# A change to a kernel

A Trainium2 kernel in raw Bass. Each change is traced through the code before it is run; then its result is given, and at the end why.

## The inputs

From the reference program:

~~~python
kernel_name = 'mk_sandwich_d1_jaxref_r8_4e9f6f'
~~~

The reference program's inputs, by name, type and shape:

~~~text
L0_attn_x: float32 [8, 256, 256]
L0_attn_w_down_q: float32 [192, 256]
L0_attn_b_down_q: float32 [192]
L0_attn_w_up_q: float32 [256, 192]
L0_attn_b_up_q: float32 [256]
L0_attn_w_down_kv: float32 [64, 256]
L0_attn_b_down_kv: float32 [64]
L0_attn_w_up_k: float32 [256, 64]
L0_attn_b_up_k: float32 [256]
L0_attn_w_up_v: float32 [256, 64]
L0_attn_b_up_v: float32 [256]
L0_attn_wq_r: float32 [256, 192]
L0_attn_bq_r: float32 [256]
L0_attn_wk_r: float32 [256, 64]
L0_attn_bk_r: float32 [256]
L0_attn_wo: float32 [256, 256]
L0_attn_bo: float32 [256]
L0_ffn_router_w: float32 [8, 256]
L0_ffn_gate_up_proj: float32 [8, 256, 1024]
L0_ffn_down_proj: float32 [8, 512, 256]
L0_ffn_shared_gate_w: float32 [256, 512]
L0_ffn_shared_up_w: float32 [256, 512]
L0_ffn_shared_down_w: float32 [512, 256]
~~~

## The kernel

This version passes the check below. Parts that the changes do not touch are left out, as marked.

~~~python
from contextlib import ExitStack
import numpy as np
import concourse.bass as bass
from concourse import mybir
F32 = mybir.dt.float32
BF16 = mybir.dt.bfloat16
I32 = mybir.dt.int32
ALU = mybir.AluOpType
ACT = mybir.ActivationFunctionType
AX = mybir.AxisListType
ds = bass.ds
P = 128
B, S, D = 8, 256, 256
NH, HD = 16, 16
DQ, DKV = 192, 64
E, I = 8, 512
NT = B * S // P
TB = S // P
KT = D // P
NR = NT + E - 1
HALF = NT // 2
EPS = 1e-5
SCALE = 1.0 / float(np.sqrt(HD))
NPART = 3
K_SLOTS = (0, 0, 0, 1, 1, 2)
Q_SLOTS = (0, 1, 2, 0, 1, 0)
NSLOT = len(K_SLOTS)
ROWS = NSLOT * HD
MROWS = ROWS + NPART
HT = P // HD
WLEN = KT * 2 * I + (I // P) * D
C_ID, C_TRI, C_COS, C_SIN = 0, 128, 256, 512
C_DESC, C_TILE, C_LE, C_NUM = 768, 776, 792, 856
C_END = C_NUM + NR
def head_minor(a):
    return np.moveaxis(a.reshape(*a.shape[:-1], -1, HT, HD), -1, -2).reshape(a.shape)
# ... lines 37 to 53 left out
    t[:, C_NUM:C_NUM + NR] = np.arange(NR)
    return t
def program(nc, x, const, w_down, w_q, w_kv, w_out, w_router, bias_col, bias_v, bias_o,
            gate_up, down, sh_gate, sh_up, sh_down, out):
    x_tok = nc.dram_tensor("x_tok", [NT * P, D], F32, kind="Internal").ap()
    x_exp = nc.dram_tensor("x_exp", [NR * P, D], F32, kind="Internal").ap()
    y_tok = nc.dram_tensor("y_tok", [NT * P, D], F32, kind="Internal").ap()
    y_exp = nc.dram_tensor("y_exp", [NR * P, D], F32, kind="Internal").ap()
    with ExitStack() as ctx:
        def sb(name, shape, dt=F32):
            return ctx.enter_context(nc.sbuf_tensor(name, shape, dt))
        def sem(name):
            return ctx.enter_context(nc.semaphore(name))
        wall = sb("wall", [P, E + 1, WLEN])
        x_sb = sb("x_sb", [P, NT, D])
# ... lines 69 to 104 left out
        stats = {n: sb(f"stats_{n}", [P, TB, 6]) for n in ("in", "at", "ff")}
        mv = {n: sb(f"mv_{n}", [P, TB, 2]) for n in ("in", "at", "ff")}
        mv2 = sb("mv2", [P, NT, 2])
        var = {n: sb(f"var_{n}", [P, TB]) for n in ("in", "at", "ff")}
# ... lines 109 to 127 left out
        pos_i = sb("pos_i", [P, NT], I32)
        pos_cur = sb("pos_cur", [P, 2], I32)
        ffn = stacks[:, :, :, :, :].rearrange("p a b h c -> p (a b h c)").bitcast(F32)
        xl = ffn[:, 0:512].rearrange("p (n c) -> p n c", n=2)
        xT = ffn[:, 512:768]
        sg = ffn[:, 1024:1536]
        hid = ffn[:, 1536:2048]
        hT = ffn[:, 2048:2560]
        ys = ffn[:, 2560:3072].rearrange("p (n c) -> p n c", n=2)
        routed = ffn[:, 3072:3584].rearrange("p (n c) -> p n c", n=2)
        shared = ffn[:, 3584:4096].rearrange("p (n c) -> p n c", n=2)
        z_sb = ffn[:, 4096:4608].rearrange("p (n c) -> p n c", n=2)
        mv_f = ffn[:, 4608:4612].rearrange("p (n c) -> p n c", n=2)
        rstd_f = ffn[:, 4612:4614]
        xr = pv[:, :].rearrange("p (n c) -> p n c", n=NT)
        bank = [ctx.enter_context(nc.psum_tensor(f"bank{i}", [P, 512], F32)) for i in range(8)]
        st_bank, sm_bank, av_bank, w0, w1, w2 = bank[0:2], bank[2:4], bank[4], bank[5], bank[6], bank[7]
        def two(t):
            return t[:, :].rearrange("p (a c) -> p a c", a=2)
        names = """passed x0_in x_in attn_w const_in
            xn_ready xnT_ps xnT_sb ct_ps ct_sb k0_ps q0_ps kr_sb qr_sb k_swap q_swap k_mul q_mul k_rot
            q_rot k0_done q0_done qk1_ps qk1_sb v_ps v_ready kh qh k_res q_res km qm kl ql stacked
            sm_ps sm_max m_parts mT_ps mT_sb m_rows0 m_rows1 st_ready exp_done av_done o_copied
            avT_ps rec_ready a_ready aT_ps aT_sb wo_ps y_ready yn_ready x1_ready mv2_kept xn2_ready xn2_out
            xn2T_ps xn2T_sb rt_ps logits_sb setup_pool setup_dve bias_sum id_ready
            in_stats in_aggr in_var in_rstd at_stats at_aggr at_var at_rstd
            ff_stats ff_aggr ff_var ff_rstd out_stats out_aggr out_var out_rstd
            w_in w67_in zeroed
            rt rt_exp oh_ready rank_ps pos_ready xr_ready scattered0
            xl_in0 xl_in1 xT_ps xT_sb g_ps u_ps sg_sb h_sb hT_ps hT_sb y_ps ys_sb y_out0 y_out1
            idx_ready gathered0 gathered1 sh_in0 sh_in1 z_ready zn_ready fin_ready out_done0 out_done1""".split()
        sm = {n: sem(n) for n in names}
        def counted(value):
            return not isinstance(value, int) or value > 0
        block = ctx.enter_context(nc.Block())
        STEPS = {h: [] for h in range(NH)}
        for h, step in ((0, "A_xnT"), (1, "m1_here"), (1, "A_ct"), (2, "A_k0"), (3, "A_q0"), (4, "A_qk1"), (5, "A_v"),
# ... lines 165 to 167 left out
        SM_AT = {9: (0, 2), 10: (2, 4), 11: (4, 6), 12: (6, 8), 13: (8, 11), 14: (11, 14), 15: (14, 16)}
        def run_slot(b, par, head, steps, first=False, last=False):
            for h in range(NH):
# ... lines 171 to 181 left out
                if h in SM_AT and not last:
                    for u in range(*SM_AT[h]):
                        steps["SM"](b + 1, 1 - par, u)
        def run_attention(eng, head, steps, tail):
            for step in ("A_xnT", "A_ct", "A_k0", "A_q0", "A_qk1", "A_v"):
                steps[step](0, 0)
# ... lines 188 to 198 left out
            tail()
        def nothing(*_):
            return None
        ALL = ("A_xnT", "A_ct", "A_k0", "A_q0", "A_qk1", "A_v", "D_avT0", "D_avT1", "D_aT", "D_wo",
               "D_xn2T", "D_router", "m", "SM")
        LAST = NT + NR - 1
        R0, B0 = HALF, HALF + NR
        def rows_of(tensors, seq, kind):
            n = {"A": seq, "R": seq - R0, "B": seq + HALF - B0}[kind]
            return tensors[kind == "R"][ds(P * n, P), :]
        def run_ffn(eng, front, body, final=nothing):
            front(0, 0, 0, "A")
            for c in range(2):
                body(c, 0, c, "A", "A")
            with eng.Fori(1, (HALF - 2) // 2) as i:
                for c in range(2):
                    body(2 * i + c, i, c, "A", "A")
            for s in (HALF - 2, HALF - 1):
                body(s, s // 2, s % 2, "A", "A" if s < HALF - 1 else "R")
            with eng.Fori(0, (NR - 1) // 2) as i:
                for c in range(2):
                    body(2 * i + R0 + c, i + R0 // 2, c, "R", "R")
            body(B0 - 1, (B0 - 1) // 2, (B0 - 1) % 2, "R", "B")
            for c in range(2):
                body(B0 + c, (B0 + c) // 2, (B0 + c) % 2, "B", "B")
                final(c, 0, c)
            with eng.Fori(1, (HALF - 2) // 2) as i:
                for c in range(2):
                    body(2 * i + B0 + c, i + (B0 + c) // 2, (B0 + c) % 2, "B", "B")
                    final(2 * i + c, i, c)
            body(LAST - 1, (LAST - 1) // 2, (LAST - 1) % 2, "B", "B")
            final(HALF - 2, (HALF - 2) // 2, 0)
            body(LAST, LAST // 2, LAST % 2, "B", None)
            final(HALF - 1, (HALF - 1) // 2, 1)
            with eng.Fori(0, (NT - HALF) // 2) as i:
                for c in range(2):
                    final(2 * i + HALF + c, i + HALF // 2, c)
        @block.sync
        def _(sp):
            x_t = x.rearrange("(n p) d -> p n d", p=P)
            sp.dma_start(x_sb[:, 0:TB, :], x_t[:, 0:TB, :]).then_inc(sm["x0_in"], 16)
            sp.dma_start(cst[:, :], const).then_inc(sm["const_in"], 16)
            loads = ((wd_sb[:, :, :], w_down.rearrange("(k p) n -> p k n", p=P)),
# ... lines 242 to 249 left out
            for dst, src in loads:
                sp.dma_start(dst, src).then_inc(sm["attn_w"], 16)
            sp.dma_start(x_sb[:, TB:NT, :], x_t[:, TB:NT, :]).then_inc(sm["x_in"], 16)
            def stack(b, par):
                if counted(NH * (b - 1)):
                    sp.wait_ge(sm["st_ready"], NH * (b - 1))
                    sp.sem_inc(sm["passed"], 1)
# ... lines 257 to 268 left out
            def m_rows(b, par, half):
                sp.wait_ge(sm["mT_sb"], 2 * b + half + 1)
                sp.dma_start(stacks[ROWS:MROWS, par, 0, 8 * half:8 * half + 8, :],
                             mT[:, :]).then_inc(sm[f"m_rows{half}"], 16)
            def xn2_store(b, par):
                sp.wait_ge(sm["xn2_ready"], TB * (b + 1))
                sp.dma_start(x_tok[ds(S * b, S), :].rearrange("(t p) d -> p t d", p=P),
                             xn2[:, :, :]).then_inc(sm["xn2_out"], 16)
            def weights(e, sig="w_in"):
                one = wall[:, ds(e, 1), :].rearrange("p e w -> p (e w)")
                sp.dma_start(one[:, 0:KT * 2 * I].rearrange("p (k f) -> p k f", k=KT),
                             gate_up[ds(D * e, D), :].rearrange("(k p) f -> p k f", p=P)
                             ).then_inc(sm[sig], 16)
                sp.dma_start(one[:, KT * 2 * I:WLEN].rearrange("p (k n) -> p k n", n=D),
                             down[ds(I * e, I), :].rearrange("(k p) n -> p k n", p=P)
                             ).then_inc(sm[sig], 16)
            def head(b, par, h, first):
                if h == NH - 1 and first:
                    sp.wait_ge(sm["setup_pool"], 1)
                    sp.dma_start(x_exp.rearrange("(n p) d -> p n d", p=P),
                                 zero[:, :].unsqueeze(1).to_broadcast([P, NR, D])).then_inc(sm["zeroed"], 16)
                if h == NH - 2:
                    if isinstance(b, int) and b == B - 1:
# ... lines 292 to 304 left out
            def tail():
                xn2_store(B - 1, 1)
                sp.wait_ge(sm["rt_ps"], B)
                sp.wait_ge(sm["xn2_out"], 16 * B)
                for e in (E - 2, E - 1):
                    weights(e, "w67_in")
            run_attention(sp, head, steps, tail)
            sp.wait_ge(sm["xn2_out"], 16 * B)
            def load(seq, n, p, kind):
                if counted(seq - 1):
                    sp.wait_ge(sm["xT_ps"], seq - 1)
                if kind == "R" and isinstance(seq, int) and seq == R0:
                    sp.wait_ge(sm["scattered0"], 16 * NT)
                sp.dma_start(xl[:, p, :], rows_of((x_tok, x_exp), seq, kind)).then_inc(sm[f"xl_in{p}"], 16)
            def body(seq, n, p, kind, then):
                if then:
                    load(seq + 1, n + p, 1 - p, then)
            def final(j, n, p):
                if counted(j - 1):
                    sp.wait_ge(sm["z_ready"], j - 1)
                sp.dma_start(shared[:, p, :], y_tok[ds(P * j, P), :]).then_inc(sm[f"sh_in{p}"], 16)
                sp.wait_ge(sm["fin_ready"], j + 1)
                sp.dma_start(out[ds(P * j, P), :], z_sb[:, p, :]).then_inc(sm[f"out_done{p}"], 16)
            def final_gated(j, n, p):
                if isinstance(j, int) and j == HALF - 1:
                    final(j, n, p)
                    if counted(16 * ((LAST + 2) // 2)):
                        sp.wait_ge(sm["y_out0"], 16 * ((LAST + 2) // 2))
                    sp.wait_ge(sm["y_out1"], 16 * ((LAST + 1) // 2))
                else:
                    final(j, n, p)
            run_ffn(sp, load, body, final_gated)
            sp.wait_ge(sm["out_done0"], 16 * NT // 2)
            sp.wait_ge(sm["out_done1"], 16 * NT // 2)
        @block.gpsimd
        def _(pool):
            pool.memset(zero[:, :], 0.0).then_inc(sm["setup_pool"], 1)
            pool.memset(neg_half[:, :], -0.5).then_inc(sm["setup_pool"], 1)
            pool.wait_ge(sm["setup_pool"], 2)
            def power(name, count, out_ap, in_ap, n):
                if counted(count):
                    pool.wait_ge(sm[f"{name}_var"], count)
                pool.tensor_tensor(out_ap, in_ap, neg_half[:, 0:1].to_broadcast([P, n]), ALU.pow
                                   ).then_inc(sm[f"{name}_rstd"], 1)
            def rotate(k, b):
                pool.wait_ge(sm[f"{k}_swap"], b + 1)
                pool.tensor_tensor(yr[k][:, :], yr[k][:, :], cst[:, C_COS:C_COS + S],
                                   ALU.mult).then_inc(sm[f"{k}_mul"], 1)
                pool.tensor_tensor(swp[k][:, :], swp[k][:, :], cst[:, C_SIN:C_SIN + S],
                                   ALU.mult).then_inc(sm[f"{k}_mul"], 1)
                pool.wait_ge(sm[f"{k}_mul"], 2 * b + 2)
                pool.tensor_tensor(yr[k][:, :], yr[k][:, :], swp[k][:, :], ALU.add
                                   ).then_inc(sm[f"{k}_rot"], 1)
            def split(k, b):
                pool.wait_ge(sm[f"{k}h"], b + 1)
                pool.tensor_tensor(full[k], full[k], parts[k][:, 0, :, :], ALU.subtract
                                   ).then_inc(sm[f"{k}_res"], 1)
                pool.wait_ge(sm[f"{k}m"], b + 1)
                pool.tensor_tensor(parts[k][:, 2, :, :], full[k], parts[k][:, 1, :, :], ALU.subtract
                                   ).then_inc(sm[f"{k}l"], 1)
# ... lines 365 to 368 left out
            def splits(b, par):
                split("k", b)
                split("q", b)
            steps["A_v"] = splits
            def d_wo(b, par):
                power("at", b + 1, rstd["at"][:, :], var["at"][:, :], TB)
                pool.wait_ge(sm["yn_ready"], TB * (b + 1))
                tile = x_sb[:, ds(TB * b, TB), :]
                pool.tensor_tensor(tile, tile, y_sb[:, :, :], ALU.add).then_inc(sm["x1_ready"], 1)
            steps["D_wo"] = d_wo
            steps["D_xn2T"] = lambda b, par: power("ff", b + 1, rstd2[:, ds(TB * b, TB)], var["ff"][:, :], TB)
            def tail():
                d_wo(B - 1, 1)
                steps["D_xn2T"](B - 1, 1)
            run_attention(pool, nothing, steps, tail)
            pool.wait_ge(sm["pos_ready"], 1)
            pool.wait_ge(sm["zeroed"], 16)
            for j in range(NT):
                pool.wait_ge(sm["xr_ready"], j + 1)
                pool.indirect_dma_start(
                    out=x_exp, out_offset=bass.IndirectOffsetOnAxis(ap=pos_i[:, j:j + 1], axis=0),
                    in_=xr[:, j, :], in_offset=None).then_inc(sm["scattered0"], 16)
            def final(j, n, p):
                if not (isinstance(n, int) and n == 0):
                    if counted(16 * n):
                        pool.wait_ge(sm[f"gathered{p}"], 16 * n)
                pool.tensor_copy(pos_cur[:, p:p + 1], pos_i[:, ds(j, 1)]).then_inc(sm["idx_ready"], 1)
                pool.wait_ge(sm["idx_ready"], j + 1)
                pool.sem_inc(sm["passed"], 1)
                if counted(j - 1):
                    pool.wait_ge(sm["z_ready"], j - 1)
                    pool.sem_inc(sm["passed"], 1)
                pool.indirect_dma_start(
                    out=routed[:, p, :], out_offset=None, in_=y_exp,
                    in_offset=bass.IndirectOffsetOnAxis(ap=pos_cur[:, p:p + 1], axis=0)).then_inc(sm[f"gathered{p}"], 16)
                pool.wait_ge(sm[f"gathered{p}"], 16 * (n + 1))
                pool.wait_ge(sm[f"sh_in{p}"], 16 * (n + 1))
                if counted(16 * n):
                    pool.wait_ge(sm[f"out_done{p}"], 16 * n)
                pool.tensor_tensor(z_sb[:, p, :], routed[:, p, :], shared[:, p, :], ALU.add
                                   ).then_inc(sm["z_ready"], 1)
                power("out", j + 1, rstd_f[:, p:p + 1], var["in"][:, p:p + 1], 1)
                pool.wait_ge(sm["zn_ready"], j + 1)
                pool.tensor_tensor(z_sb[:, p, :], z_sb[:, p, :],
                                   x_sb[:, ds(j, 1), :].rearrange("p a c -> p (a c)"), ALU.add
                                   ).then_inc(sm["fin_ready"], 1)
            pool.wait_ge(sm["y_out0"], 16 * ((B0 + 1) // 2))
            pool.wait_ge(sm["y_out1"], 16 * (B0 // 2))
            for c in range(2):
                final(c, 0, c)
            with pool.Fori(1, NT // 2) as i:
                for c in range(2):
                    final(2 * i + c, i, c)
        @block.scalar
        def _(act):
            def xnT_copy(b, par):
                act.wait_ge(sm["xnT_ps"], b + 1)
                act.activation(xnT, two(w0), ACT.Copy).then_inc(sm["xnT_sb"], 1)
            def ct_copy(b, par):
                if isinstance(b, int) and b == 0:
                    act.wait_ge(sm["bias_sum"], 1)
                act.wait_ge(sm["ct_ps"], b + 1)
                if counted(b):
                    act.wait_ge(sm["v_ps"], b)
                for m in range(2):
                    act.activation(ctT[:, m, :], two(w1)[:, m, :], ACT.Identity, bias=bcol[:, m:m + 1]
                                   ).then_inc(sm["ct_sb"], 1)
            def rope_copy(k, bank_, col):
                def f(b, par):
                    act.wait_ge(sm[f"{k}0_ps"], b + 1)
                    if counted(b):
                        act.wait_ge(sm[f"{k}0_done"], b)
                    act.activation(yr[k][:, :], two(bank_)[:, 1, :], ACT.Identity,
                                   bias=bcol[:, col:col + 1]).then_inc(sm[f"{k}r_sb"], 1)
                return f
            def qk1_copy(b, par):
                act.wait_ge(sm["qk1_ps"], b + 1)
                if counted(b):
                    act.wait_ge(sm["kl"], b)
                if counted(b):
                    act.wait_ge(sm["ql"], b)
                act.activation(kf[:, 1, :], two(w0)[:, 1, :], ACT.Identity, bias=bcol[:, 7:8]
                               ).then_inc(sm["qk1_sb"], 1)
                act.activation(qf[:, 1, :], two(w0)[:, 0, :], ACT.Identity, bias=bcol[:, 3:4]
                               ).then_inc(sm["qk1_sb"], 1)
            def high_mid(b, par):
                act.wait_ge(sm["qk1_sb"], 2 * b + 2)
                if counted(16 * 4 * NSLOT * b):
                    act.wait_ge(sm["stacked"], 16 * 4 * NSLOT * b)
                for k in ("k", "q"):
                    act.wait_ge(sm[f"{k}0_done"], b + 1)
                    act.activation(parts[k][:, 0, :, :], full[k], ACT.Copy).then_inc(sm[f"{k}h"], 1)
                for k in ("k", "q"):
                    act.wait_ge(sm[f"{k}_res"], b + 1)
                    act.activation(parts[k][:, 1, :, :], full[k], ACT.Copy).then_inc(sm[f"{k}m"], 1)
            def mT_copy(b, par, half):
                act.wait_ge(sm["mT_ps"], 2 * b + half + 1)
                if half:
                    act.wait_ge(sm["m_rows0"], 16 * (b + 1))
                else:
                    if counted(16 * b):
                        act.wait_ge(sm["m_rows1"], 16 * b)
                act.activation(mT[:, :], w2[:, 0:P].bitcast(BF16)[0:NPART * NH // 2, :], ACT.Copy
                               ).then_inc(sm["mT_sb"], 1)
            def o_copy(b, half):
                act.wait_ge(sm["av_done"], NH * b + 8 * half + 8)
                if counted(2 * b):
                    act.wait_ge(sm["avT_ps"], 2 * b)
                act.activation(o_sb[:, 2 * half:2 * half + 2, :], two(av_bank), ACT.Copy
                               ).then_inc(sm["o_copied"], 1)
            def head(b, par, h, first):
                act.wait_ge(sm["st_ready"], NH * b + h + 1)
                if counted(NH * b + h - 3):
                    act.wait_ge(sm["av_done"], NH * b + h - 3)
                act.activation(probs[:, h % 4, :], st_bank[h % 2][:, :], ACT.Exp, scale=SCALE
                               ).then_inc(sm["exp_done"], 1)
                if h == 0 and not first:
                    o_copy(b - 1, 1)
                if h == 8:
                    o_copy(b, 0)
# ... lines 489 to 496 left out
            def aT_copy(b, par):
                act.wait_ge(sm["aT_ps"], b + 1)
                if counted(b):
                    act.wait_ge(sm["wo_ps"], b)
                act.activation(aT[:, :, :], two(w2), ACT.Copy).then_inc(sm["aT_sb"], 1)
            def xn2T_copy(b, par):
                act.wait_ge(sm["xn2T_ps"], b + 1)
                if counted(b):
                    act.wait_ge(sm["rt_ps"], b)
                act.activation(xn2T[:, :, :], two(w2), ACT.Copy).then_inc(sm["xn2T_sb"], 1)
            steps["D_aT"] = aT_copy
            steps["D_xn2T"] = xn2T_copy
            def tail():
                o_copy(B - 1, 1)
                aT_copy(B - 1, 1)
                xn2T_copy(B - 1, 1)
            run_attention(act, head, steps, tail)
            act.wait_ge(sm["rt"], 1)
            act.activation(score[:, :], lmax[:, :], ACT.Exp, scale=-1.0).then_inc(sm["rt_exp"], 1)
            def front(seq, n, p, kind):
                act.wait_ge(sm["xT_ps"], seq + 1)
                act.activation(xT, bank[0][:, 0:KT * P], ACT.Copy).then_inc(sm["xT_sb"], 1)
                act.wait_ge(sm["g_ps"], seq + 1)
                act.activation(sg, bank[1][:, :], ACT.Silu).then_inc(sm["sg_sb"], 1)
            def body(seq, n, p, kind, then):
                if then:
                    front(seq + 1, n + p, 1 - p, then)
                act.wait_ge(sm["y_ps"], seq + 1)
                if counted(16 * n):
                    act.wait_ge(sm[f"y_out{p}"], 16 * n)
                act.activation(ys[:, p, :], bank[4][:, 0:D], ACT.Copy).then_inc(sm["ys_sb"], 1)
                act.wait_ge(sm["ys_sb"], seq + 1)
                act.dma_start(rows_of((y_tok, y_exp), seq, kind), ys[:, p, :]).then_inc(sm[f"y_out{p}"], 16)
            run_ffn(act, front, body)
        @block.vector
        def _(dve):
            dve.memset(ones_bf[:, :], 1.0).then_inc(sm["setup_dve"], 1)
            for par in range(2):
                dve.memset(v_aug[:, par, :, :, HD:2 * HD], 1.0).then_inc(sm["setup_dve"], 1)
# ... lines 536 to 539 left out
            def ln_head(name, b, tiles, stat, mean_var, var_ap, n):
                for t in range(n):
                    dve.bn_stats(stat[:, t, :], tiles(t)).then_inc(sm[f"{name}_stats"], 1)
                dve.wait_ge(sm[f"{name}_stats"], n * (b + 1))
                dve.sem_inc(sm["passed"], 1)
                for t in range(n):
                    dve.bn_aggr(mean_var(t), stat[:, t, :]).then_inc(sm[f"{name}_aggr"], 1)
                dve.wait_ge(sm[f"{name}_aggr"], n * (b + 1))
            def a_norm(b, par):
                if isinstance(b, int) and b <= 1:
                    dve.wait_ge(sm["x0_in" if b == 0 else "x_in"], 16)
                tiles = lambda t: x_sb[:, ds(TB * b + t, 1), :].rearrange("p a c -> p (a c)")
                ln_head("in", b, tiles, stats["in"], lambda t: mv["in"][:, t, :], var["in"], TB)
# ... lines 553 to 557 left out
                for t in range(TB):
                    dve.tensor_scalar(xn[:, t, :], tiles(t), mv["in"][:, t, 0:1], rstd["in"][:, t:t + 1],
                                      ALU.subtract, ALU.mult).then_inc(sm["xn_ready"], 1)
            SWAP = [i ^ HT for i in range(32)]
            def swap(k, col, bank_):
                def f(b, par):
                    dve.wait_ge(sm[f"{k}r_sb"], b + 1)
                    dve.sem_inc(sm["passed"], 1)
                    dve.stream_shuffle(swp[k][:, :], yr[k][:, :], SWAP).then_inc(sm[f"{k}_swap"], 1)
                return f
            def add0(k, col, bank_):
                def f(b, par):
                    dve.wait_ge(sm[f"{k}_rot"], b + 1)
                    if counted(b):
                        dve.wait_ge(sm[f"{k}l"], b)
                    dve.scalar_tensor_tensor(full[k][:, 0, :], two(bank_)[:, 0, :], bcol[:, col:col + 1],
                                             yr[k][:, :], ALU.add, ALU.add).then_inc(sm[f"{k}0_done"], 1)
                return f
            k_swap, q_swap = swap("k", 5, w0), swap("q", 2, w1)
            k_add, q_add = add0("k", 5, w0), add0("q", 2, w1)
            def v_add(b, par):
                dve.wait_ge(sm["v_ps"], b + 1)
                if counted(NH * (b - 1)):
                    dve.wait_ge(sm["av_done"], NH * (b - 1))
                dve.tensor_tensor(v_aug[:, par, :, :, 0:HD],
                                  two(w1).rearrange("p t (h d) -> p t h d", d=HD),
                                  bv_sb[:, :].rearrange("p (h d) -> p h d", d=HD).unsqueeze(1)
                                  .to_broadcast([P, TB, NH, HD]), ALU.add).then_inc(sm["v_ready"], 1)
            def sm_max(b, par, u):
                half, qt, pair = u // 8, (u // 4) % 2, u % 4
                dve.wait_ge(sm["sm_ps"], NH * b + u + 1)
                dve.tensor_reduce(nmax[:, half, qt, 2 * pair:2 * pair + 2], two(sm_bank[u % 2]), AX.X,
                                  ALU.max, negate=True).then_inc(sm["sm_max"], 1)
# ... lines 591 to 647 left out
            def d_router(b, par):
                dve.wait_ge(sm["rt_ps"], b + 1)
                dve.tensor_copy(logits[:, ds(TB * b, TB), :],
                                w2[:, 0:TB * E].rearrange("p (t e) -> p t e", e=E)).then_inc(sm["logits_sb"], 1)
# ... lines 652 to 654 left out
            def q0_step(b, par):
                k_add(b, par)
                q_swap(b, par)
# ... lines 658 to 667 left out
            def bias_sums():
                if counted(16 * 8):
                    dve.wait_ge(sm["attn_w"], 16 * 8)
                dve.tensor_tensor(bcol[:, 3:4], bcol[:, 8:9], bcol[:, 9:10], ALU.add)
                dve.tensor_tensor(bcol[:, 7:8], bcol[:, 10:11], bcol[:, 11:12], ALU.add
                                  ).then_inc(sm["bias_sum"], 1)
            bias_sums()
            def tail():
                b = B - 1
                divide(0)(b, 1)
                divide(1)(b, 1)
                d_wo(b, 1)
                d_xn2(b, 1)
                d_router(b, 1)
            run_attention(dve, nothing, steps, tail)
            done = [0]
            def chain(ins):
                done[0] += 1
                ins.then_inc(sm["rt"], 1)
                if counted(done[0]):
                    dve.wait_ge(sm["rt"], done[0])
            def spread(ap, n):
                return ap.unsqueeze(2).to_broadcast([P, NT, n])
# ... lines 691 to 716 left out
            chain(dve.tensor_reduce(pos[:, :], work_r[:, :, :], AX.X, ALU.add))
            dve.tensor_copy(pos_i[:, :], pos[:, :]).then_inc(sm["pos_ready"], 1)
            dve.wait_ge(sm["mv2_kept"], B)
            for j in range(NT):
                dve.tensor_scalar(xr[:, j, :], x_sb[:, j, :], mv2[:, j, 0:1], gain[:, j:j + 1],
                                  ALU.subtract, ALU.mult).then_inc(sm["xr_ready"], 1)
            chain(dve.tensor_tensor(cmp_e[:, :, :], cnt[:, 2, :].unsqueeze(1).to_broadcast([P, NR, E]),
                                    cst[:, C_NUM:C_NUM + NR].unsqueeze(2).to_broadcast([P, NR, E]), ALU.is_le))
            chain(dve.tensor_reduce(eid[:, :], cmp_e[:, :, :], AX.X, ALU.add))
            chain(dve.tensor_scalar(eid[:, :], eid[:, :], float(E - 1), None, ALU.min))
            dve.tensor_copy(eid_i[:, :], eid[:, :]).then_inc(sm["pos_ready"], 1)
            def front(seq, n, p, kind):
                dve.wait_ge(sm["sg_sb"], seq + 1)
                dve.wait_ge(sm["u_ps"], seq + 1)
                dve.tensor_tensor(hid, sg, bank[2][:, :], ALU.mult).then_inc(sm["h_sb"], 1)
            def body(seq, n, p, kind, then):
                dve.wait_ge(sm["hT_ps"], seq + 1)
                dve.tensor_copy(hT, bank[3][:, :]).then_inc(sm["hT_sb"], 1)
                if then:
                    front(seq + 1, n + p, 1 - p, then)
            def final(j, n, p):
                dve.wait_ge(sm["z_ready"], j + 1)
                dve.bn_stats(stats["in"][:, p, :], z_sb[:, p, :]).then_inc(sm["out_stats"], 1)
                dve.wait_ge(sm["out_stats"], j + 1)
                dve.sem_inc(sm["passed"], 1)
                dve.bn_aggr(mv_f[:, p, :], stats["in"][:, p, :]).then_inc(sm["out_aggr"], 1)
                dve.wait_ge(sm["out_aggr"], j + 1)
                dve.tensor_scalar(var["in"][:, p:p + 1], mv_f[:, p, 1:2], EPS, None, ALU.add
                                  ).then_inc(sm["out_var"], 1)
                dve.wait_ge(sm["out_rstd"], j + 1)
                dve.tensor_scalar(z_sb[:, p, :], z_sb[:, p, :], mv_f[:, p, 0:1], rstd_f[:, p:p + 1],
                                  ALU.subtract, ALU.mult).then_inc(sm["zn_ready"], 1)
            run_ffn(dve, front, body, final)
        @block.tensor
        def _(pe):
            ident = cst[:, C_ID:C_ID + P]
            def products(out_ap, pairs):
                for n, (lhsT, rhs) in enumerate(pairs):
                    last = pe.matmul(out_ap, lhsT, rhs, start=(n == 0), stop=(n == len(pairs) - 1))
                return last
            def turn(out_ap, in_ap):
                return pe.transpose(out_ap, in_ap, ident)
            def a_xnT(b, par):
                if isinstance(b, int) and b == 0:
                    pe.wait_ge(sm["const_in"], 16)
                pe.wait_ge(sm["xn_ready"], TB * (b + 1))
                if counted(2 * b):
                    pe.wait_ge(sm["qk1_sb"], 2 * b)
                for k in range(KT):
                    for t in range(TB):
                        last = turn(two(w0)[:, k, P * t:P * t + P], xn[:, t, P * k:P * k + P])
                last.then_inc(sm["xnT_ps"], 1)
# ... lines 769 to 779 left out
            def a_k0(b, par):
                pe.wait_ge(sm["ct_sb"], 2 * b + 2)
                for r in range(2):
                    last = products(two(w0)[:, r, :], [(wkv_sb[:, D * r:D * r + P], ctT[:, 1, :])])
                last.then_inc(sm["k0_ps"], 1)
            def a_q0(b, par):
                for r in range(2):
                    last = products(two(w1)[:, r, :], [(wq_sb[:, k, D * r:D * r + P], ctT[:, k, :])
                                                       for k in range(KT)])
                last.then_inc(sm["q0_ps"], 1)
            def a_qk1(b, par):
                pe.wait_ge(sm["kr_sb"], b + 1)
                pe.wait_ge(sm["k0_done"], b + 1)
                products(two(w0)[:, 0, :], [(wq_sb[:, k, D * r + P:D * r + 2 * P], ctT[:, k, :])
                                            for k in range(KT) for r in range(2)])
                products(two(w0)[:, 1, :], [(wkv_sb[:, D * r + P:D * r + 2 * P], ctT[:, 1, :])
                                            for r in range(2)]).then_inc(sm["qk1_ps"], 1)
            def a_v(b, par):
                pe.wait_ge(sm["qr_sb"], b + 1)
                pe.wait_ge(sm["q0_done"], b + 1)
                for t in range(TB):
                    last = products(two(w1)[:, t, :], [(ctT[:, 1, P * t:P * t + P], wkv_sb[:, 2 * D:3 * D])])
                last.then_inc(sm["v_ps"], 1)
# ... lines 803 to 871 left out
            def a_turn(b, par):
                pe.wait_ge(sm["a_ready"], 2 * b + 2)
                for k in range(KT):
                    for t in range(TB):
                        last = turn(two(w2)[:, k, P * t:P * t + P], a_sb[:, t, P * k:P * k + P])
                last.then_inc(sm["aT_ps"], 1)
            def d_wo(b, par):
                pe.wait_ge(sm["aT_sb"], b + 1)
                for t in range(TB):
                    last = products(two(w2)[:, t, :], [(aT[:, k, P * t:P * t + P], wo_sb[:, k, :])
                                                       for k in range(KT)])
                last.then_inc(sm["wo_ps"], 1)
            def d_xn2T(b, par):
                pe.wait_ge(sm["xn2_ready"], TB * (b + 1))
                for k in range(KT):
                    for t in range(TB):
                        last = turn(two(w2)[:, k, P * t:P * t + P], xn2[:, t, P * k:P * k + P])
                last.then_inc(sm["xn2T_ps"], 1)
            def d_router(b, par):
                pe.wait_ge(sm["xn2T_sb"], b + 1)
                for t in range(TB):
                    last = products(w2[:, E * t:E * t + E], [(xn2T[:, k, P * t:P * t + P], wr_sb[:, k, :])
                                                             for k in range(KT)])
                last.then_inc(sm["rt_ps"], 1)
# ... lines 896 to 898 left out
            def tail():
                b = B - 1
                probs_v(b, 1, NH - 1)
                for step in ("D_avT0", "D_avT1", "D_aT", "D_wo", "D_xn2T", "D_router"):
                    steps[step](b, 1)
# ... lines 904 to 917 left out
            pe.wait_ge(sm["w_in"], 16 * (2 * (E - 2) + 3))
            def gate_up_of(kind, seq):
                if kind != "R":
                    return lambda k, r: wall[:, E, 2 * I * k + I * r:2 * I * k + I * r + I], \
                           lambda k: wall[:, E, KT * 2 * I + D * k:KT * 2 * I + D * k + D]
                e = pe.value_load(eid_i[0:1, ds(seq - R0, 1)], min_val=0, max_val=E - 1)
                flat_w = wall[:, :, :].rearrange("p e w -> p (e w)")
                return lambda k, r: flat_w[:, ds(e * WLEN + 2 * I * k + I * r, I)], \
                       lambda k: flat_w[:, ds(e * WLEN + KT * 2 * I + D * k, D)]
            def x_turn(seq, n, p, kind):
                pe.wait_ge(sm[f"xl_in{p}"], 16 * (n + 1))
                for k in range(KT):
                    last = turn(bank[0][:, P * k:P * k + P], xl[:, p, P * k:P * k + P])
                last.then_inc(sm["xT_ps"], 1)
            def gate_and_up(seq, n, p, kind):
                w, _ = gate_up_of(kind, seq)
                pe.wait_ge(sm["xT_sb"], seq + 1)
                for r, sig in ((0, "g_ps"), (1, "u_ps")):
                    products(bank[1 + r][:, :], [(xT[:, P * k:P * k + P], w(k, r)) for k in range(KT)]
                             ).then_inc(sm[sig], 1)
            def front(seq, n, p, kind):
                x_turn(seq, n, p, kind)
                gate_and_up(seq, n, p, kind)
            def body(seq, n, p, kind, then):
                if then:
                    x_turn(seq + 1, n + p, 1 - p, then)
                pe.wait_ge(sm["h_sb"], seq + 1)
                for k in range(I // P):
                    last = turn(bank[3][:, P * k:P * k + P], hid[:, P * k:P * k + P])
                last.then_inc(sm["hT_ps"], 1)
                if then == "R" and kind == "A":
                    pe.wait_ge(sm["pos_ready"], 2)
                    pe.wait_ge(sm["w67_in"], 64)
                if then:
                    gate_and_up(seq + 1, n + p, 1 - p, then)
                _, w = gate_up_of(kind, seq)
                pe.wait_ge(sm["hT_sb"], seq + 1)
                if counted(seq):
                    pe.wait_ge(sm["ys_sb"], seq)
                products(bank[4][:, 0:D], [(hT[:, P * k:P * k + P], w(k)) for k in range(I // P)]
                         ).then_inc(sm["y_ps"], 1)
            run_ffn(pe, front, body)
def kernel(**inputs):
    import concourse.bacc as bacc
    from concourse.bass_utils import run_bass_kernel_spmd
    g = {k: np.asarray(v) for k, v in inputs.items()}
    f = np.float32
    def padded(a, rows):
        return np.concatenate([np.zeros((rows, a.shape[1]), f), a], 0)
    wq = np.zeros((D, 2 * D), f)
    wq[0:DQ, 0:D] = head_minor(g["L0_attn_w_up_q"].T)
    wq[0:DQ, D:2 * D] = head_minor(g["L0_attn_wq_r"].T)
    wkv = np.concatenate([padded(head_minor(g["L0_attn_w_up_k"].T), P - DKV),
                          padded(head_minor(g["L0_attn_wk_r"].T), P - DKV),
                          padded(g["L0_attn_w_up_v"].T, P - DKV)], 1)
    col = np.zeros((P, 12), f)
    bd = np.concatenate([g["L0_attn_b_down_q"], g["L0_attn_b_down_kv"]]).reshape(2, P)
    bq, bqr, bk, bkr = (head_minor(g[f"L0_attn_{n}"]).reshape(2, P) for n in ("b_up_q", "bq_r", "b_up_k", "bk_r"))
    for c, v in ((0, bd[0]), (1, bd[1]), (2, bq[0]), (4, bqr[0]), (5, bk[0]), (6, bkr[0]),
                 (8, bq[1]), (9, bqr[1]), (10, bk[1]), (11, bkr[1])):
        col[:, c] = v
    arrays = {
        "x": g["L0_attn_x"].reshape(B * S, D),
        "const": constants(),
        "w_down": np.concatenate([g["L0_attn_w_down_q"].T, g["L0_attn_w_down_kv"].T], 1),
        "w_q": wq, "w_kv": wkv,
        "w_out": g["L0_attn_wo"].T, "w_router": g["L0_ffn_router_w"].T,
        "bias_col": col,
        "bias_v": np.zeros(0), "bias_o": np.zeros(0),
        "gate_up": g["L0_ffn_gate_up_proj"].reshape(E * D, 2 * I),
        "down": g["L0_ffn_down_proj"].reshape(E * I, D),
        "sh_gate": g["L0_ffn_shared_gate_w"], "sh_up": g["L0_ffn_shared_up_w"],
        "sh_down": g["L0_ffn_shared_down_w"],
    }
    arrays["bias_v"] = g["L0_attn_b_up_v"].reshape(1, D)
    arrays["bias_o"] = g["L0_attn_bo"].reshape(1, D)
    nc = bacc.Bacc("TRN2", target_bir_lowering=False, num_devices=1)
    aps = []
    for n in list(arrays):
        arrays[n] = np.ascontiguousarray(arrays[n])
        aps.append(nc.dram_tensor(n, list(arrays[n].shape), F32, kind="ExternalInput").ap())
    out = nc.dram_tensor("out", [B * S, D], F32, kind="ExternalOutput").ap()
    program(nc, *aps, out)
    r = run_bass_kernel_spmd(nc, [arrays], core_ids=[0])
    return r.results[0]["out"].reshape(B, S, D)
~~~

## The check

Each version is built for the chip and then run in the instruction-level simulator with its race detector on. The run must end, and the outputs must be finite and agree with the reference within bounds. A version can fail by a data race, a semaphore race, a deadlock, NaN or inf, wrong values, a read of memory that it has not written, or a refusal by the build. The simulator fills memory that was never written with NaN and refuses most reads of bytes that still belong to an earlier tile.

## Change 1, to the kernel above

~~~diff
--- before.py
+++ after.py
@@ -57,7 +57,6 @@
             gate_up, down, sh_gate, sh_up, sh_down, out):
     x_tok = nc.dram_tensor("x_tok", [NT * P, D], F32, kind="Internal").ap()
     x_exp = nc.dram_tensor("x_exp", [NR * P, D], F32, kind="Internal").ap()
-    y_tok = nc.dram_tensor("y_tok", [NT * P, D], F32, kind="Internal").ap()
     y_exp = nc.dram_tensor("y_exp", [NR * P, D], F32, kind="Internal").ap()
     with ExitStack() as ctx:
         def sb(name, shape, dt=F32):
@@ -134,14 +133,17 @@
         hid = ffn[:, 1536:2048]
         hT = ffn[:, 2048:2560]
         ys = ffn[:, 2560:3072].rearrange("p (n c) -> p n c", n=2)
-        routed = ffn[:, 3072:3584].rearrange("p (n c) -> p n c", n=2)
-        shared = ffn[:, 3584:4096].rearrange("p (n c) -> p n c", n=2)
-        z_sb = ffn[:, 4096:4608].rearrange("p (n c) -> p n c", n=2)
-        mv_f = ffn[:, 4608:4612].rearrange("p (n c) -> p n c", n=2)
-        rstd_f = ffn[:, 4612:4614]
+        z_sb = ffn[:, 3072:4096].rearrange("p (n g c) -> p n g c", n=2, g=2)
+        mv_f = ffn[:, 4096:4104].rearrange("p (n g c) -> p n g c", n=2, g=2)
+        rstd_f = ffn[:, 4104:4108].rearrange("p (n g) -> p n g", n=2)
+        var_f = ffn[:, 4108:4112].rearrange("p (n g) -> p n g", n=2)
+        stats_f = ffn[:, 4112:4136].rearrange("p (n g c) -> p n g c", n=2, g=2)
+        y_first = ffn[:, 4608:4608 + HALF * D].rearrange("p (n c) -> p n c", n=HALF)
         xr = pv[:, :].rearrange("p (n c) -> p n c", n=NT)
+        routed = xr
         bank = [ctx.enter_context(nc.psum_tensor(f"bank{i}", [P, 512], F32)) for i in range(8)]
         st_bank, sm_bank, av_bank, w0, w1, w2 = bank[0:2], bank[2:4], bank[4], bank[5], bank[6], bank[7]
+        y_bank = bank[4], bank[7]
         def two(t):
             return t[:, :].rearrange("p (a c) -> p a c", a=2)
         names = """passed x0_in x_in attn_w const_in
@@ -155,7 +157,7 @@
             w_in w67_in zeroed
             rt rt_exp oh_ready rank_ps pos_ready xr_ready scattered0
             xl_in0 xl_in1 xT_ps xT_sb g_ps u_ps sg_sb h_sb hT_ps hT_sb y_ps ys_sb y_out0 y_out1
-            idx_ready gathered0 gathered1 sh_in0 sh_in1 z_ready zn_ready fin_ready out_done0 out_done1""".split()
+            gathered0 gathered1 gathered2 z_ready zn_ready fin_ready out_done0 out_done1""".split()
         sm = {n: sem(n) for n in names}
         def counted(value):
             return not isinstance(value, int) or value > 0
@@ -203,10 +205,10 @@
                "D_xn2T", "D_router", "m", "SM")
         LAST = NT + NR - 1
         R0, B0 = HALF, HALF + NR
-        def rows_of(tensors, seq, kind):
+        def rows_of(seq, kind):
             n = {"A": seq, "R": seq - R0, "B": seq + HALF - B0}[kind]
-            return tensors[kind == "R"][ds(P * n, P), :]
-        def run_ffn(eng, front, body, final=nothing):
+            return (x_exp if kind == "R" else x_tok)[ds(P * n, P), :]
+        def run_ffn(eng, front, body, final=nothing, before_finals=nothing):
             front(0, 0, 0, "A")
             for c in range(2):
                 body(c, 0, c, "A", "A")
@@ -215,10 +217,13 @@
                     body(2 * i + c, i, c, "A", "A")
             for s in (HALF - 2, HALF - 1):
                 body(s, s // 2, s % 2, "A", "A" if s < HALF - 1 else "R")
-            with eng.Fori(0, (NR - 1) // 2) as i:
+            for s in (R0, R0 + 1):
+                body(s, s // 2, s % 2, "R", "R")
+            with eng.Fori(1, (NR - 1) // 2) as i:
                 for c in range(2):
                     body(2 * i + R0 + c, i + R0 // 2, c, "R", "R")
             body(B0 - 1, (B0 - 1) // 2, (B0 - 1) % 2, "R", "B")
+            before_finals()
             for c in range(2):
                 body(B0 + c, (B0 + c) // 2, (B0 + c) % 2, "B", "B")
                 final(c, 0, c)
@@ -230,9 +235,6 @@
             final(HALF - 2, (HALF - 2) // 2, 0)
             body(LAST, LAST // 2, LAST % 2, "B", None)
             final(HALF - 1, (HALF - 1) // 2, 1)
-            with eng.Fori(0, (NT - HALF) // 2) as i:
-                for c in range(2):
-                    final(2 * i + HALF + c, i + HALF // 2, c)
         @block.sync
         def _(sp):
             x_t = x.rearrange("(n p) d -> p n d", p=P)
@@ -315,27 +317,17 @@
                     sp.wait_ge(sm["xT_ps"], seq - 1)
                 if kind == "R" and isinstance(seq, int) and seq == R0:
                     sp.wait_ge(sm["scattered0"], 16 * NT)
-                sp.dma_start(xl[:, p, :], rows_of((x_tok, x_exp), seq, kind)).then_inc(sm[f"xl_in{p}"], 16)
+                sp.dma_start(xl[:, p, :], rows_of(seq, kind)).then_inc(sm[f"xl_in{p}"], 16)
             def body(seq, n, p, kind, then):
                 if then:
                     load(seq + 1, n + p, 1 - p, then)
-            def final(j, n, p):
-                if counted(j - 1):
-                    sp.wait_ge(sm["z_ready"], j - 1)
-                sp.dma_start(shared[:, p, :], y_tok[ds(P * j, P), :]).then_inc(sm[f"sh_in{p}"], 16)
-                sp.wait_ge(sm["fin_ready"], j + 1)
-                sp.dma_start(out[ds(P * j, P), :], z_sb[:, p, :]).then_inc(sm[f"out_done{p}"], 16)
-            def final_gated(j, n, p):
-                if isinstance(j, int) and j == HALF - 1:
-                    final(j, n, p)
-                    if counted(16 * ((LAST + 2) // 2)):
-                        sp.wait_ge(sm["y_out0"], 16 * ((LAST + 2) // 2))
-                    sp.wait_ge(sm["y_out1"], 16 * ((LAST + 1) // 2))
-                else:
-                    final(j, n, p)
-            run_ffn(sp, load, body, final_gated)
-            sp.wait_ge(sm["out_done0"], 16 * NT // 2)
-            sp.wait_ge(sm["out_done1"], 16 * NT // 2)
+            def final(c, n, p):
+                sp.wait_ge(sm["fin_ready"], c + 1)
+                sp.dma_start(out.rearrange("(g r) d -> r g d", g=2)[ds(P * c, P), :, :], z_sb[:, p, :, :]
+                             ).then_inc(sm[f"out_done{p}"], 16)
+            run_ffn(sp, load, body, final)
+            sp.wait_ge(sm["out_done0"], 16 * HALF // 2)
+            sp.wait_ge(sm["out_done1"], 16 * HALF // 2)
         @block.gpsimd
         def _(pool):
             pool.memset(zero[:, :], 0.0).then_inc(sm["setup_pool"], 1)
@@ -388,37 +380,28 @@
                 pool.indirect_dma_start(
                     out=x_exp, out_offset=bass.IndirectOffsetOnAxis(ap=pos_i[:, j:j + 1], axis=0),
                     in_=xr[:, j, :], in_offset=None).then_inc(sm["scattered0"], 16)
-            def final(j, n, p):
-                if not (isinstance(n, int) and n == 0):
-                    if counted(16 * n):
-                        pool.wait_ge(sm[f"gathered{p}"], 16 * n)
-                pool.tensor_copy(pos_cur[:, p:p + 1], pos_i[:, ds(j, 1)]).then_inc(sm["idx_ready"], 1)
-                pool.wait_ge(sm["idx_ready"], j + 1)
-                pool.sem_inc(sm["passed"], 1)
-                if counted(j - 1):
-                    pool.wait_ge(sm["z_ready"], j - 1)
-                    pool.sem_inc(sm["passed"], 1)
-                pool.indirect_dma_start(
-                    out=routed[:, p, :], out_offset=None, in_=y_exp,
-                    in_offset=bass.IndirectOffsetOnAxis(ap=pos_cur[:, p:p + 1], axis=0)).then_inc(sm[f"gathered{p}"], 16)
-                pool.wait_ge(sm[f"gathered{p}"], 16 * (n + 1))
-                pool.wait_ge(sm[f"sh_in{p}"], 16 * (n + 1))
-                if counted(16 * n):
-                    pool.wait_ge(sm[f"out_done{p}"], 16 * n)
-                pool.tensor_tensor(z_sb[:, p, :], routed[:, p, :], shared[:, p, :], ALU.add
-                                   ).then_inc(sm["z_ready"], 1)
-                power("out", j + 1, rstd_f[:, p:p + 1], var["in"][:, p:p + 1], 1)
-                pool.wait_ge(sm["zn_ready"], j + 1)
-                pool.tensor_tensor(z_sb[:, p, :], z_sb[:, p, :],
-                                   x_sb[:, ds(j, 1), :].rearrange("p a c -> p (a c)"), ALU.add
+            def gather(c, name):
+                for j in (HALF + c, c):
+                    pool.indirect_dma_start(
+                        out=routed[:, j, :], out_offset=None, in_=y_exp,
+                        in_offset=bass.IndirectOffsetOnAxis(ap=pos_i[:, j:j + 1], axis=0)).then_inc(sm[name], 16)
+            def before_finals():
+                pool.wait_ge(sm["scattered0"], 16 * NT)
+                pool.wait_ge(sm["y_out0"], 16 * ((NR + 1) // 2))
+                pool.wait_ge(sm["y_out1"], 16 * (NR // 2))
+                for c, name in ((0, "gathered0"), (1, "gathered1"), (2, "gathered2"), (3, "gathered2")):
+                    gather(c, name)
+            x_two = x_sb[:, :, :].rearrange("p (g n) d -> p n g d", g=2)
+            def final(c, n, p):
+                power("out", c + 1, rstd_f[:, p, :], var_f[:, p, :], 2)
+                pool.wait_ge(sm["zn_ready"], 2 * c + 2)
+                pool.tensor_tensor(z_sb[:, p, :, :], z_sb[:, p, :, :],
+                                   x_two[:, ds(c, 1), :, :].rearrange("p a g d -> p (a g) d"), ALU.add
                                    ).then_inc(sm["fin_ready"], 1)
-            pool.wait_ge(sm["y_out0"], 16 * ((B0 + 1) // 2))
-            pool.wait_ge(sm["y_out1"], 16 * (B0 // 2))
-            for c in range(2):
-                final(c, 0, c)
-            with pool.Fori(1, NT // 2) as i:
-                for c in range(2):
-                    final(2 * i + c, i, c)
+                if isinstance(c, int) and c == 0:
+                    for rest in range(4, HALF):
+                        gather(rest, "gathered2")
+            run_ffn(pool, nothing, nothing, final, before_finals)
         @block.scalar
         def _(act):
             def xnT_copy(b, par):
@@ -521,12 +504,19 @@
             def body(seq, n, p, kind, then):
                 if then:
                     front(seq + 1, n + p, 1 - p, then)
+                if kind == "B":
+                    return
                 act.wait_ge(sm["y_ps"], seq + 1)
-                if counted(16 * n):
-                    act.wait_ge(sm[f"y_out{p}"], 16 * n)
-                act.activation(ys[:, p, :], bank[4][:, 0:D], ACT.Copy).then_inc(sm["ys_sb"], 1)
+                if kind == "A":
+                    act.activation(y_first[:, ds(seq, 1), :].rearrange("p a c -> p (a c)"), y_bank[p][:, 0:D],
+                                   ACT.Copy).then_inc(sm["ys_sb"], 1)
+                    return
+                if not (isinstance(seq, int) and seq < R0 + 2):
+                    if counted(16 * (n - R0 // 2)):
+                        act.wait_ge(sm[f"y_out{p}"], 16 * (n - R0 // 2))
+                act.activation(ys[:, p, :], y_bank[p][:, 0:D], ACT.Copy).then_inc(sm["ys_sb"], 1)
                 act.wait_ge(sm["ys_sb"], seq + 1)
-                act.dma_start(rows_of((y_tok, y_exp), seq, kind), ys[:, p, :]).then_inc(sm[f"y_out{p}"], 16)
+                act.dma_start(y_exp[ds(P * (seq - R0), P), :], ys[:, p, :]).then_inc(sm[f"y_out{p}"], 16)
             run_ffn(act, front, body)
         @block.vector
         def _(dve):
@@ -734,19 +724,39 @@
                 dve.tensor_copy(hT, bank[3][:, :]).then_inc(sm["hT_sb"], 1)
                 if then:
                     front(seq + 1, n + p, 1 - p, then)
-            def final(j, n, p):
-                dve.wait_ge(sm["z_ready"], j + 1)
-                dve.bn_stats(stats["in"][:, p, :], z_sb[:, p, :]).then_inc(sm["out_stats"], 1)
-                dve.wait_ge(sm["out_stats"], j + 1)
+            def normalise(c, p):
+                dve.wait_ge(sm["out_rstd"], c + 1)
+                for g in range(2):
+                    dve.tensor_scalar(z_sb[:, p, g, :], z_sb[:, p, g, :], mv_f[:, p, g, 0:1],
+                                      rstd_f[:, p, g:g + 1], ALU.subtract, ALU.mult
+                                      ).then_inc(sm["zn_ready"], 1)
+            def final(c, n, p):
+                if not (isinstance(c, int) and c == 0):
+                    normalise(c - 1, 1 - p)
+                dve.wait_ge(sm["y_ps"], c + B0 + 1)
+                if isinstance(c, int) and c < 2:
+                    dve.wait_ge(sm[f"gathered{c}"], 32)
+                else:
+                    dve.wait_ge(sm["gathered2"], 32 * (HALF - 2))
+                    dve.wait_ge(sm[f"out_done{p}"], 16 * n)
+                for g, y in ((1, y_bank[(B0 + p) % 2][:, 0:D]),
+                             (0, y_first[:, ds(c, 1), :].rearrange("p a d -> p (a d)"))):
+                    dve.tensor_tensor(z_sb[:, p, g, :], y,
+                                      routed[:, ds(c + HALF * g, 1), :].rearrange("p a d -> p (a d)"), ALU.add
+                                      ).then_inc(sm["z_ready"], 1)
+                dve.wait_ge(sm["z_ready"], 2 * c + 2)
                 dve.sem_inc(sm["passed"], 1)
-                dve.bn_aggr(mv_f[:, p, :], stats["in"][:, p, :]).then_inc(sm["out_aggr"], 1)
-                dve.wait_ge(sm["out_aggr"], j + 1)
-                dve.tensor_scalar(var["in"][:, p:p + 1], mv_f[:, p, 1:2], EPS, None, ALU.add
+                for g in range(2):
+                    dve.bn_stats(stats_f[:, p, g, :], z_sb[:, p, g, :]).then_inc(sm["out_stats"], 1)
+                dve.wait_ge(sm["out_stats"], 2 * c + 2)
+                dve.sem_inc(sm["passed"], 1)
+                for g in range(2):
+                    dve.bn_aggr(mv_f[:, p, g, :], stats_f[:, p, g, :]).then_inc(sm["out_aggr"], 1)
+                dve.wait_ge(sm["out_aggr"], 2 * c + 2)
+                dve.tensor_scalar(var_f[:, p, :], mv_f[:, p, :, 1], EPS, None, ALU.add
                                   ).then_inc(sm["out_var"], 1)
-                dve.wait_ge(sm["out_rstd"], j + 1)
-                dve.tensor_scalar(z_sb[:, p, :], z_sb[:, p, :], mv_f[:, p, 0:1], rstd_f[:, p:p + 1],
-                                  ALU.subtract, ALU.mult).then_inc(sm["zn_ready"], 1)
             run_ffn(dve, front, body, final)
+            normalise(HALF - 1, 1)
         @block.tensor
         def _(pe):
             ident = cst[:, C_ID:C_ID + P]
@@ -952,9 +962,12 @@
                     gate_and_up(seq + 1, n + p, 1 - p, then)
                 _, w = gate_up_of(kind, seq)
                 pe.wait_ge(sm["hT_sb"], seq + 1)
-                if counted(seq):
-                    pe.wait_ge(sm["ys_sb"], seq)
-                products(bank[4][:, 0:D], [(hT[:, P * k:P * k + P], w(k)) for k in range(I // P)]
+                if kind == "B" and not (isinstance(seq, int) and seq < B0 + 2):
+                    pe.wait_ge(sm["z_ready"], 2 * (seq - B0) - 3)
+                else:
+                    if counted(seq - 1):
+                        pe.wait_ge(sm["ys_sb"], seq - 1)
+                products(y_bank[p][:, 0:D], [(hT[:, P * k:P * k + P], w(k)) for k in range(I // P)]
                          ).then_inc(sm["y_ps"], 1)
             run_ffn(pe, front, body)
 def kernel(**inputs):
~~~

### Trace

1. Diff in order, with NT=16, HALF=8, NR=23, R0=8, B0=31, LAST=38.
 - DRAM `y_tok` goes; `y_exp` stays.
 - `ffn` views: `shared` goes; `z_sb` 3072:4096, small tiles 4096:4136, `y_first` 4608:6656. `routed` becomes an alias of `xr`. `y_bank` = bank 4 and bank 7.
 - Semaphores `idx_ready`, `sh_in0`, `sh_in1` go; `gathered2` comes.
 - `rows_of` loses an argument. `run_ffn` peels R trips 8 and 9, adds `before_finals`, drops the last finals loop.
 - SP: `final` waits `fin_ready` and stores a pair of tiles; `final_gated` goes.
 - Pool: gathers of pairs 0 to 3 ahead of the finals, the rest at the end of `final(0)`; `final` does the power and the residual add; Pool now walks `run_ffn`.
 - ACT: A rows go to `y_first`, R rows to `ys` and `y_exp`, B rows are skipped.
 - DVE: `normalise` is split off and delayed by one final; `final` adds, then computes statistics.
 - PE: the y matmul alternates banks; new waits.

2. Space in `ffn`. The declaration of `stacks` is left out, but its five axes (p, parity, pair member, 16 heads, c) with c = 256 in bf16 give 16384 elements, or 8192 F32. `y_first` ends at 4608 + 2048 = 6656. The views do not overlap: 4136 is below 4608, and `ys` ends at 3072. No trouble there on that reading.

3. Can PE overwrite a y bank before it is read? Seq s waits `ys_sb >= s-1`, the evacuation of s-2, which used the same bank. Seq 2 waits 1; seq 10 waits 9; seq 31 waits 30 (seq 29, bank 7); seq 32 waits 31 (seq 30, bank 4). For seq 33 the wait is `z_ready >= 1`: final 0 reads `y_bank[(31+0)%2]`, bank 7, in its g=1 add, which comes first. Seq 38 waits 11, which is final 5's first add (2*5+1), for seq 36. Each reuse has its line.

4. First use of bank 7 by seq 1 has no `ys_sb` wait. Earlier readers of `w2` include DVE's `d_router`; PE's y matmul of seq 1 waits `hT_sb >= 2`, issued by DVE after those reads, in its own strict FIFO queue. The lines of the rank matmul are left out; nothing printed shows a conflict.

5. Counts of `y_out`. Only R rows store now. Even seqs 8..30 are 12, so 192 = 16*((23+1)//2); odd seqs 9..29 are 11, so 176. ACT at seq 10 has n=5 and waits 16*(5-4)=16; at seq 30 n=15, so 176, the 11 even stores 8..28. Correct.

6. Who writes `routed` before it is read? `gather(c)` fills tiles c and 8+c. Pool first waits `scattered0 >= 256`, so the scatters have read `xr`. DVE waits `gathered0 >= 32`, `gathered1 >= 32`, then `gathered2 >= 32*6 = 192`, the full total of six pairs. By the Trainium skill's page on DMA, only the full count tells that data has landed; each wait asks for a full total.

7. The reuse of `z_sb`: DVE at c=2 waits `out_done0 >= 16`, the store of c=0. At c=7, n=3, it waits 48, three stores on p=1. The distance is right.

8. Now the new order of `normalise`. On DVE `final(0)` skips it because of `if not (isinstance(c, int) and c == 0)`. So `zn_ready` gets its first two increments in `final(1)`, through `normalise(0, 0)`. In `run_ffn`, `final(1)` stands behind `body(32)`. What does DVE's `body(32)` need? First `dve.wait_ge(sm["hT_ps"], 33)`, then, with `then` = "B", `front(33)` with `sg_sb >= 34` and `u_ps >= 34`.

9. PE's `body(32)` begins with `x_turn(33, 16, 1, "B")`, whose first line is `pe.wait_ge(sm["xl_in1"], 16 * 17)`, or 272. Only after that come the transposes that raise `hT_ps` to 33. Loads on p=1 are the odd seqs: 1, 3, ..., 31 make 16 loads, 256. The 17th is the load of seq 33.

10. Who issues the load of seq 33? SP's `body(seq)` calls `load(seq + 1, ...)`, so it is in SP's `body(32)`. SP's stream in the peeled B part is: `body(31)` issues load 32; `final(0)`; `body(32)` issues load 33; `final(1)`. SP's `final(0)` begins with `sp.wait_ge(sm["fin_ready"], 1)`, and nothing after it on SP can start until it is met.

11. Who raises `fin_ready` to 1? Only Pool's `final(0)`, after `pool.wait_ge(sm["zn_ready"], 2)`. Only `normalise` increments `zn_ready`; the two increments for c=0 come in DVE's `final(1)`. Could another path raise either one? The `names` list is shared, but no other printed line increments `zn_ready` or `fin_ready`, and the trailing `normalise(HALF - 1, 1)` is at the end of DVE's stream.

12. The circle, then: SP `final(0)` waits for `fin_ready` 1; Pool waits for `zn_ready` 2; DVE must first leave `body(32)`, waiting on `hT_ps` 33; PE waits on `xl_in1` 272; SP's load 33 lies behind SP `final(0)`. Before the change DVE ran its own normalisation inside `final(0)`, ahead of `body(32)`, so `fin_ready` 1 did not depend on load 33. One load ahead (32) is not enough for the delayed normalisation.

13. Is the point reached at all? Seq 30 and 31 finish: load 31 comes from `body(30)`, load 32 from `body(31)`; PE's `body(31)` turns seq 32 and raises `y_ps` to 32. ACT's last R store gives Pool its 192 and 176; the first gathers run; DVE's `final(0)` completes its adds and `out_var` 1; Pool posts `out_rstd` 1. Then all stop.

14. Remaining places. Pool's operands (`x_two`, `z_sb`, `var_f`) are in SBUF, legal for that engine. DVE's add has one PSUM input for g=1 and none for g=0. The merge `p a g d -> p (a g) d` has a of size 1, so its stride is irrelevant to the addresses. Pool's empty loops resemble those ACT and PE already had around `nothing`.

15. Weighing: nothing printed shows an earlier race, wrong value or refusal. The four-engine circle of step 12 holds on every schedule, since each wait is in a queue's program order. The run should stop with SP at `fin_ready`, Pool at `zn_ready`, DVE at `hT_ps` and PE at `xl_in1`.

Verdict before the run: it deadlocks (chance of passing: 3 in 100).

### Result

The version deadlocked.

~~~text
DeadlockException: Deadlock detected!
simulate(): machine quiescent with 37 timeline(s) still parked — deadlock:
  core 0 I-1765: parked on SemWait { wait: SyncWait { sync_type: semaphore, id: 194, ant_name: Some("xT_ps"), wait_mode: sem_ge_imm, wait_value: Some(34), wait_reg: None }, receive_overhead_ns: 8 }
  core 0 I-2915: parked on SemWait { wait: SyncWait { sync_type: semaphore, id: 200, ant_name: Some("hT_ps"), wait_mode: sem_ge_imm, wait_value: Some(33), wait_reg: None }, receive_overhead_ns: 7 }
  core 0 I-478: parked on SemWait { wait: SyncWait { sync_type: semaphore, id: 211, ant_name: Some("fin_ready"), wait_mode: sem_ge_imm, wait_value: Some(1), wait_reg: None }, receive_overhead_ns: 0 }
  core 0 I-5264: parked on SemWait { wait: SyncWait { sync_type: semaphore, id: 193, ant_name: Some("xl_in1"), wait_mode: sem_ge_imm, wait_value: Some(272), wait_reg: None }, receive_overhead_ns: 29 }
[cut]
~~~

## Trying a fix

Step 12 found this fault. In the message, `fin_ready` 1 is SP's `final(0)`, `hT_ps` 33 DVE's `body(32)`, `xl_in1` 272 PE's `x_turn(33)`; `xT_ps` 34 is ACT's `front(33)`, a bystander. Pool's wait is likely cut. SP must issue load 33 before waiting for the delayed normalisation.

~~~diff
--- before.py
+++ after.py
@@ -322,9 +322,13 @@
                 if then:
                     load(seq + 1, n + p, 1 - p, then)
-            def final(c, n, p):
+            def store(c, p):
                 sp.wait_ge(sm["fin_ready"], c + 1)
                 sp.dma_start(out.rearrange("(g r) d -> r g d", g=2)[ds(P * c, P), :, :], z_sb[:, p, :, :]
                              ).then_inc(sm[f"out_done{p}"], 16)
+            def final(c, n, p):
+                if not (isinstance(c, int) and c == 0):
+                    store(c - 1, 1 - p)
             run_ffn(sp, load, body, final)
+            store(HALF - 1, 1)
             sp.wait_ge(sm["out_done0"], 16 * HALF // 2)
             sp.wait_ge(sm["out_done1"], 16 * HALF // 2)
~~~

SP now issues load c+32 before it waits for `fin_ready` c, the same delay as DVE's `normalise`. DVE's `final(c)` needs the store of c-2, which SP issues in `final(c - 1)`, so `out_done` closes no new circle. The trailing store completes four stores per parity, 64 each. The new risk is the address from `c - 1` inside the loop, and a race in the finals that the deadlock hid. The counts as recounted favour a pass. Chance of passing: 87 in 100.

The patched version passed the check.

The run confirms that the patched order ends without deadlock or reported race and with outputs within bounds; the patched version was not run on a chip. The patch cures the fault and keeps DVE's delayed `normalise`. The stores of pairs 0 to 5 are now issued one SP body later, behind one more load; that of pair 6 comes after a body that loads nothing, and that of pair 7 keeps its place in SP's order. The delayed store and the trailing `store(HALF - 1, 1)` were tested only together. The printed code shows no other place to mend.

## Why change 1 failed

The rule comes from the code: each engine executes its waits in program order, so a wait must not stand ahead of the work on its own queue that its increment needs.

In the kernel before the change SP's `final(0)` also waited for `fin_ready` ahead of `body(32)`, but DVE normalised within its own `final(0)`, ahead of its `body(32)`. A chip would hang too: the Trainium skill's hang page names unsatisfiable semaphore waits as a cause.

The trace in hindsight. The verdict before the run was right. Steps 8 to 12 decided it, and they hold: the delayed `normalise`, then the load of seq 33 behind SP's `final(0)`.

Step 2 rested on the left-out declaration of `stacks`, with c = 256 assumed, and step 4 on the left-out rank matmul. The failing run stopped before most finals. The patched version ran through all of them and passed, so in the simulator no fault arose from either place.

To carry over. When a change delays one engine's step past other work, such as its next loop body, check every other engine's wait that depends on that step's result: if the wait stands ahead of anything that this other work needs, such as a load, move through the queues with real counts until the circle closes or breaks.
